# A change to a kernel

A Trainium2 kernel in raw Bass. Each change is traced through the code before it is run; then its result is given, and at the end why.

## The inputs

The reference program's inputs, by name, type and shape:

~~~text
L0_attn_x: float32 [2, 2048, 512]
L0_attn_Wq: float32 [512, 512]
L0_attn_Wkv: float32 [512, 128]
L0_attn_Wk: float32 [128, 512]
L0_attn_Wv: float32 [128, 512]
L0_attn_Wo: float32 [512, 512]
L0_ffn_gate_w: float32 [512, 32]
L0_ffn_w_gate: float32 [32, 512, 352]
L0_ffn_w_up: float32 [32, 512, 352]
L0_ffn_w_down: float32 [32, 352, 512]
L0_ffn_sw_gate: float32 [512, 704]
L0_ffn_sw_up: float32 [512, 704]
L0_ffn_sw_down: float32 [704, 512]
L1_attn_W_in: float32 [512, 1536]
L1_attn_b_in: float32 [1536]
L1_attn_W_out: float32 [512, 512]
L1_attn_b_out: float32 [512]
L1_attn_gamma: float32 [512]
L1_attn_beta: float32 [512]
L1_ffn_router_weight: float32 [8, 512]
L1_ffn_sh_gate: float32 [2048, 512]
L1_ffn_sh_up: float32 [2048, 512]
L1_ffn_sh_down: float32 [512, 2048]
L1_ffn_r_gate: float32 [256, 512]
L1_ffn_r_up: float32 [256, 512]
L1_ffn_r_down: float32 [512, 256]
~~~

## The kernel

This version passes the check below. Parts that the changes do not touch are left out, as marked.

~~~python
from contextlib import ExitStack
import concourse.bass as bass
import numpy as np
from concourse import mybir
ALU = mybir.AluOpType
ACT = mybir.ActivationFunctionType
AX = mybir.AxisListType
F32 = mybir.dt.float32
F32R = mybir.dt.float32r
I32 = mybir.dt.int32
U32 = mybir.dt.uint32
P = 128
D = 512
KC = D // P
B, S = 2, 2048
T = B * S
TILES = T // P
GT = 4
G = GT * P
GROUPS = T // G
# ... lines 21 to 28 left out
M = 352
MC = 3
MR = M - 2 * P
SH = 2 * M
SHB = 6
SHR = SH - 5 * P
# ... lines 35 to 38 left out
SIG_ONE = 16.6355
SIG_ZERO = -88.7
INTER, MOE_INTER = 2048, 256
# ... lines 42 to 47 stand in the diff
    def row(i, own_first):
        qi = i * P + np.arange(P)[:, None]
# ... lines 50 to 56 left out
def scope(nc, adopted=()):
    ctx, sems = ExitStack(), list(adopted)
# ... lines 59 to 66 left out
    sb = lambda name, shape, dt=F32: ctx.enter_context(nc.sbuf_tensor(name, shape, dt))
    ps = lambda name, shape, dt=F32: ctx.enter_context(nc.psum_tensor(name, shape, dt))
    return ctx, sb, ps, sem
def f(ap):
    return ap.bitcast(F32)
# ... lines 72 to 75 left out
class Chain:
    def __init__(self, eng, sem, base=0):
        self.eng, self.sem, self.base, self.n = eng, sem, base, 0
# ... lines 79 to 81 left out
    def wait(self):
        self.eng.wait_ge(self.sem, self.base + self.n)
# ... lines 84 to 98 left out
def phase_front(nc, env):
    ctx, sb, ps, sem = scope(nc)
# ... lines 101 to 115 left out
    with ctx:
# ... lines 117 to 140 left out
        before = sb("r_before", [P, P])
# ... lines 142 to 167 left out
        def released(eng, n):
            if items[n][0] == "V":
                eng.wait_ge(hi_done, act_count[n])
            else:
                eng.wait_ge(lo_done, dve_count[n])
# ... lines 173 to 189 left out
        def _(sp):
# ... lines 191 to 233 left out
            for b in range(2):
                sp.wait_ge(xn_out[b], 16 * (GROUPS // 2))
# ... lines 236 to 432 left out
        def _(pe):
# ... lines 434 to 463 left out
            for g in range(GROUPS):
                x2 = lambda c, t: [xT[g % 2][h][:, c, t] for h in range(2)]
# ... lines 466 to 501 left out
def phase_attend(nc, env):
    ctx, sb, ps, sem = scope(nc)
# ... lines 504 to 519 left out
    with ctx:
# ... lines 521 to 671 left out
        STEPS = range(N + 33 - NH)
# ... lines 673 to 999 left out
def phase_experts(nc, env):
    ctx, sb, ps, sem = scope(nc, (env.w0_in,))
    with ctx:
# ... lines 1003 to 1006 left out
        wd = [[sb(f"e_wd{i}{h}", [P, MC, D], F32R) for h in range(2)] for i in range(2)]
# ... lines 1008 to 1013 left out
        sg = sb("e_sg", [P, M])
        hv = sb("e_h", [P, M])
# ... lines 1016 to 1021 left out
        psU = ps("e_psU", [P, D])
# ... lines 1023 to 1033 left out
        gu_full, sg_ready, h_ready = sem("e_gu_full"), sem("e_sg_ready"), sem("e_h_ready")
# ... lines 1035 to 1038 left out
        def first_of(eng, e, most=MAXT, least=0):
# ... lines 1040 to 1142 left out
        def _(sp):
# ... lines 1144 to 1171 left out
            def finish(n, b):
                sp.dma_start(env.gu_raw0[:, :], env.wgu0[:, 0:2 * KC * P]).then_inc(env.gu0_in, 16)
                for h in range(2):
                    sp.dma_start(f(env.x0[h][:, :, :]), env.xT_d[h, 0]).then_inc(env.x0_in, 16)
            experts(sp, nothing, tile, ahead, load, finish)
        @block.tensor
        def _(pe):
            def turn_h(i):
                pe.wait_ge(h_ready, done(i))
# ... lines 1181 to 1193 left out
            def tile(i, b, old, j, part):
# ... lines 1195 to 1208 left out
                pe.wait_ge(h_ready, done(i - 1))
# ... lines 1210 to 1225 left out
        def _(act):
            def split(e, half, b, start, part):
                if part == 0:
                    act.wait_ge(w_in[b], 64 * (half + 1))
                if part < 2:
                    c = slice(2 * part, 2 * part + 2)
                    act.activation(gu[b][0][:, c, :, :], raw_gu[b][:, c, :, :], ACT.Copy).then_inc(w_hi, 1)
                else:
                    if start is not None:
                        act.wait_ge(y_full, done(start - 1))
                    act.activation(wd[b][0][:, :, :], raw_d[b][:, :, :], ACT.Copy).then_inc(w_hi, 1)
            def hi_h(i):
                act.wait_ge(y_full, done(i - 1))
                act.wait_ge(hT_full, done(i))
                act.activation(hT[0][:, :, :], psH[:, :, :], ACT.Copy).then_inc(hT_hi, 1)
            def weigh(i):
# ... lines 1242 to 1244 left out
                act.activation(yw[:, :], y[:, :], ACT.Copy, scale=ws[:, 0:1]).then_inc(yw_ready, 1)
            def tile(i, b, old, j, part):
                act.wait_ge(gu_full, done(i - 1))
                act.wait_ge(xT_full, done(i))
                act.activation(xT[0][:, :, :], psX[:, :, :], ACT.Copy).then_inc(xT_hi, 1)
# ... lines 1250 to 1255 left out
                act.wait_ge(h_ready, done(i - 1))
                act.activation(sg[:, :], psG[:, 0:M], ACT.Silu).then_inc(sg_ready, 1)
# ... lines 1258 to 1263 left out
        def _(dve):
# ... lines 1265 to 1283 left out
            def lo_h(i):
                dve.wait_ge(hT_hi, done(i))
                dve.tensor_tensor(hT[1][:, :, :], psH[:, :, :], f(hT[0][:, :, :]), ALU.subtract).then_inc(hT_split, 1)
# ... lines 1287 to 1290 left out
            def tile(i, b, old, j, part):
                dve.wait_ge(xT_hi, done(i))
                dve.tensor_tensor(xT[1][:, :, :], psX[:, :, :], f(xT[0][:, :, :]), ALU.subtract).then_inc(xT_split, 1)
# ... lines 1294 to 1298 left out
                dve.wait_ge(sg_ready, done(i))
                dve.wait_ge(hT_full, done(i - 1))
                dve.tensor_tensor(hv[:, :], sg[:, :], psU[:, 0:M], ALU.mult).then_inc(h_ready, 1)
# ... lines 1302 to 1306 left out
def phase_mix(nc, env):
    ctx, sb, ps, sem = scope(nc, (env.x0_in, env.gu0_in))
    NB = SHB
    STEPS = 3 * NB
    QS = GROUPS * NB
    XS = 8
    SUM_AT = 2
    GB = GROUPS // B
    ADD_AT = 27
# ... lines 1316 to 1324 stand in the diff
        hv = [sb(f"b_h{i}", [P, G]) for i in range(2)]
        h2 = [[sb(f"b_hT{i}{h}", [P, G], F32R) for h in range(2)] for i in range(2)]
        acc, s_in, x1 = (sb("c_" + n, [P, GT, D]) for n in ("acc", "s", "x1"))
# ... lines 1328 to 1352 left out
        psU = ps("b_psU", [P, G])
# ... lines 1354 to 1359 left out
        x2_in = [env.x0_in, sem("b_x2_in1")]
        gu_in = [env.gu0_in, sem("b_gu_in1")]
        wd_in = [sem(f"b_wd_in{i}") for i in range(2)]
        gu_hi, gu_split, wd_hi, wd_split = sem("b_gu_hi"), sem("b_gu_split"), sem("b_wd_hi"), sem("b_wd_split")
        g_full, u_full, d_done = sem("b_g_full"), sem("b_u_full"), sem("b_d_done")
        sg_ready, h_ready, h_hi, h_split = sem("b_sg"), sem("b_h"), sem("b_h_hi"), sem("b_h_split")
# ... lines 1366 to 1369 left out
        xn_ready, x_full, x_hi, x_split = sem("c_xn"), sem("c_x_full"), sem("c_x_hi"), sem("c_x_split")
# ... lines 1371 to 1380 left out
        f_full, b_out, centred, t_out = sem("i_full"), sem("i_b_out"), sem("i_centred"), sem("i_t_out")
        kept = [sem(f"i_kept{i}") for i in range(2)]
        i_hi, i_split = sem("i_hi"), sem("i_split")
# ... lines 1384 to 1390 stand in the diff
        def wgt(b, h, c, a, k):
# ... lines 1392 to 1401 stand in the diff
                    after = [(g, rel) for g, rel in ((it - 1, k), (it - 2, k + STEPS)) if 0 <= g < GROUPS]
                    yield (it if it < GROUPS else None), k, after
# ... lines 1404 to 1415 stand in the diff
            def x2_load(g):
                for h in range(2):
                    sp.dma_start(f(x2[g % 2][h][:, :, :]), env.xT_d[h, g]).then_inc(x2_in[g % 2], 16)
            gu_load(1)
            wd_load(0)
            wd_load(1)
            sp.dma_start(wr_raw[:, :, :], env.router_w.rearrange("(c p) n -> p c n", p=P)).then_inc(wr_in, 16)
            sp.wait_ge(gu_split, 1)
            gu_load(2)
            for g, k, after in steps():
# ... lines 1426 to 1437 stand in the diff
                    if g == 0 and k == 15:
                        sp.wait_ge(f_full, TURN)
                        sp.dma_start(s_in[:, :, :], groups(env.s_d)[0]).then_inc(s_loaded, 16)
                    if g == 1 and k == 0:
                        sp.wait_ge(f_full, TURN + KC)
                        sp.wait_ge(i_split, KC)
                        sp.dma_start(x1[:, :, :], groups(env.x)[0]).then_inc(x_in, 16)
# ... lines 1445 to 1448 left out
                for n, rel in after:
                    if n + 1 < GROUPS and rel == 6:
                        sp.wait_ge(x1_ready, GT * (n + 1))
                        sp.dma_start(acc[:, :, :], groups(env.acc_d[0:T, :])[n + 1]).then_inc(acc_in, 16)
                        sp.dma_start(s_in[:, :, :], groups(env.s_d)[n + 1]).then_inc(s_loaded, 16)
                    if n + 1 < GROUPS and rel == 15:
# ... lines 1455 to 1460 stand in the diff
                b = t % 2
                pool.wait_ge(trig_in[b], 16 * (t // 2 + 1))
# ... lines 1463 to 1486 left out
            pool.wait_ge(x2_in[0], 32)
# ... lines 1488 to 1497 left out
            for g, k, after in steps():
                for n, rel in after:
                    if rel == 5:
                        pool.wait_ge(x1_ready, GT * (n + 1))
                        pool.dma_start(groups(env.x1_d)[n], x1[:, :, :]).then_inc(x1_out, 16)
                    if (t := tile_at(n, rel, XS + 1)) is not None:
                        pool.wait_ge(x_split, t + 1)
                        for h in range(2):
                            pool.dma_start(env.xT1_d[h, t], f(xT[t % 2][h][:, :, :])).then_inc(xT_out[t % 2], 16)
                    if (t := tile_at(n, rel, XS + 4)) is not None:
                        rotate(t)
            for b in range(2):
                pool.wait_ge(xT_out[b], 32 * (TILES // 2))
            pool.wait_ge(x1_out, 16 * GROUPS)
        @block.tensor
# ... lines 1513 to 1523 stand in the diff
                    return
                elif q:
                    pe.wait_ge(h_ready, q)
                for c in range(KC):
                    if narrow(q):
                        ins = mm3(pe, psG[:, :], [wgt_both(q % 2, h, c) for h in range(2)],
                                  [x2[g % 2][h][:, c, :] for h in range(2)], c == 0, c == KC - 1)
                    else:
                        ins = mm3(pe, (psG, psU)[a][:, :], [wgt(q % 2, h, c, a, k) for h in range(2)],
                                  [x2[g % 2][h][:, c, :] for h in range(2)], c == 0, c == KC - 1)
                ins.then_inc((g_full, u_full)[a], 1)
            def down_of(q):
                g, m = divmod(q, NB)
                k = width(m)
                pe.wait_ge(h_split, q + 1)
# ... lines 1539 to 1545 left out
                ins.then_inc(d_done, 1)
# ... lines 1547 to 1572 left out
            def similar(b):
                pe.wait_ge(added, GT * GB * (b + 1))
                pe.wait_ge(kv_ready, 2 * min(GT * GB * (b + 1) + 1, TILES))
# ... lines 1576 to 1579 left out
            def fold(u):
                v = u - 2
                if BIAS <= v < MEAN:
                    pe.wait_ge(b_out, v + 1)
# ... lines 1584 to 1598 left out
                pe.wait_ge(centred, KC) if n < KC else pe.wait_ge(b_out, 1)
# ... lines 1600 to 1603 left out
            for g, k, after in steps():
                if g is not None and k % 3 < 2:
                    gate_up(g, k // 3, k % 3)
                elif k % 3 == 2 and g is not None and g * NB + k // 3:
# ... lines 1608 to 1613 stand in the diff
                for n, rel in after:
                    if (t := tile_at(n, rel, XS)) is not None:
                        turn(t)
                    if (t := tile_at(n, rel, XS + 2)) is not None:
# ... lines 1618 to 1621 left out
                    if rel == A_AT and n % GB == GB - 1:
                        similar(n // GB)
        @block.scalar
        def _(act):
            def gu_upper(q):
# ... lines 1627 to 1646 stand in the diff
                act.activation(h2[q % 2][0][0:k, :], hv[q % 2][0:k, :], ACT.Copy).then_inc(h_hi, 1)
            def gates(g):
# ... lines 1649 to 1659 left out
            def x_upper(t):
# ... lines 1661 to 1664 left out
                act.activation(xT[t % 2][0][:, :, :], psX[:, :, :], ACT.Copy).then_inc(x_hi, 1)
# ... lines 1666 to 1675 left out
            def fold_out(u):
                act.wait_ge(f_full, u + 1)
                if u < MEAN:
                    act.activation(bq if u == 0 else env.bkv[:, u - 1, :], fold_bank(u), ACT.Copy).then_inc(b_out, 1)
                elif u >= TURN:
# ... lines 1681 to 1683 left out
                    act.activation(xn[n % 2][:, :], fold_bank(u), ACT.Copy).then_inc(t_out, 1)
# ... lines 1685 to 1692 left out
            act.activation(env.wkv1[0][:, :, 2 * D:3 * CW], wr_raw[:, :, :], ACT.Copy).then_inc(wr_hi, 1)
            for g, k, after in steps():
                if g is not None:
                    m = k // 3
                    q = g * NB + m
                    if k % 3 == 0:
                        gate(q)
                    elif k % 3 == 1:
# ... lines 1701 to 1708 stand in the diff
                            fold_out(u)
                    if k in (14, 15):
                        fold_upper(2 * (k - 14))
                        fold_upper(2 * (k - 14) + 1)
                for n, rel in after:
# ... lines 1714 to 1729 left out
                    if rel == 25:
                        act.wait_ge(nn_ready, n + 1)
                        act.activation(rn[n % 2][:, :], nn[n % 2][:, :], ACT.Sqrt).then_inc(nroot_ready, 1)
        @block.vector
        def _(dve):
# ... lines 1735 to 1741 stand in the diff
                k = width(m)
                dve.wait_ge(wd_hi, m + 1)
# ... lines 1744 to 1758 stand in the diff
            def sums(g):
                dve.wait_ge(d_done, NB * (g + 1))
# ... lines 1761 to 1763 left out
            def residual(t):
# ... lines 1765 to 1771 left out
                dve.tensor_tensor(x1[:, j, :], s_in[:, j, :], x1[:, j, :], ALU.add).then_inc(x1_ready, 1)
# ... lines 1773 to 1804 left out
            def x_lower(t):
                dve.wait_ge(x_hi, t + 1)
# ... lines 1807 to 1812 left out
            def last_keys(t):
                dve.wait_ge(l_full, t + 1)
                if t == 0:
                    dve.wait_ge(b_out, 3)
# ... lines 1817 to 1852 left out
            def centre(a):
                dve.wait_ge(f_full, MEAN + a + 1)
                for k in range(KC):
                    dve.scalar_tensor_tensor(w[k][:, a, :], w[k][:, a, :], gamma[:, k:k + 1], fold_bank(MEAN + a),
                                             ALU.mult, ALU.subtract).then_inc(centred, 1)
            def fold_lower(k):
                dve.wait_ge(i_hi, k + 1)
                upper, lower = (env.wkv1[h][:, k, 0:2 * D].rearrange("p (a n) -> p a n", a=2) for h in range(2))
                dve.tensor_tensor(lower, w[k][:, 1:3, :], f(upper), ALU.subtract).then_inc(i_split, 1)
# ... lines 1862 to 1888 left out
            dve.tensor_tensor(env.wkv1[1][:, :, 2 * D:3 * CW], wr_raw[:, :, :], f(env.wkv1[0][:, :, 2 * D:3 * CW]),
                              ALU.subtract).then_inc(wr_split, 1)
            for g, k, after in steps():
                if g is not None:
                    m = k // 3
                    q = g * NB + m
                    if k % 3 == 1:
                        product(q)
                        if g == 0 and m + 1 < NB:
# ... lines 1898 to 1905 stand in the diff
                    if rel == SUM_AT:
                        sums(n)
                    if rel in (3, 4):
                        residual(GT * n + 2 * (rel - 3))
                        residual(GT * n + 2 * (rel - 3) + 1)
# ... lines 1911 to 1929 left out
                    if rel == A_AT and n % GB == GB - 1:
                        dve.wait_ge(a_full, n // GB + 1)
                        dve.tensor_copy(env.aparts[:, n // GB, :], psA).then_inc(a_used, 1)
def phase_last(nc, env):
    ctx, sb, ps, sem = scope(nc)
# ... lines 1935 to 1947 stand in the diff
        y = [sb(f"d_y{i}", [P, D]) for i in range(2)]
        cmb = sb("d_cmb", [P, G])
        x1 = sb("d_x1", [P, GT, D])
# ... lines 1951 to 1955 left out
        wqT = sb("m_wqT", [P, KC, D + P])
        a = sb("m_a", [P, B, KC])
        bout = sb("m_bout", [1, D])
# ... lines 1959 to 1965 left out
        psU = ps("d_psU", [P, G])
        psY = [ps(f"d_psY{i}", [P, D]) for i in range(GT)]
        psP = [ps(f"d_psP{i}", [P, D]) for i in range(2)]
        x2_in = [sem(f"d_x2_in{i}") for i in range(2)]
        gu_in = [sem(f"d_gu_in{i}") for i in range(2)]
        wd_in = [sem(f"d_wd_in{i}") for i in range(2)]
        gu_hi, gu_split, wd_hi, wd_split = sem("d_gu_hi"), sem("d_gu_split"), sem("d_wd_hi"), sem("d_wd_split")
        g_full, u_full, d_done = sem("d_g_full"), sem("d_u_full"), sem("d_d_done")
        sg_ready, h_ready, h_hi, h_split = sem("d_sg"), sem("d_h"), sem("d_h_hi"), sem("d_h_split")
        cmb_in = sem("d_cmb_in")
        x1_in, xn_ready, y_ready, res_ready = sem("d_x1_in"), sem("d_xn"), sem("d_y"), sem("d_res")
        out = [sem(f"d_out{j}") for j in range(GT)]
        wq_in, aw_in, bout_in, ready = sem("m_wq_in"), sem("m_aw_in"), sem("m_bout_in"), sem("m_ready")
# ... lines 1979 to 1983 left out
        groups = lambda d: d.rearrange("(g j p) d -> g p j d", p=P, j=GT)
# ... lines 1985 to 2005 left out
        def use_at(g, k, kind):
# ... lines 2007 to 2015 left out
            inside = {"tile": A_AT <= k < A_AT + 4 * GT, "matrix": M_AT <= k < M_AT + 3 * KC}
            return u if u in number and inside.get(kind, True) else None
        @block.sync
        def _(sp):
            def gu_load(q):
# ... lines 2021 to 2026 stand in the diff
                        sp.dma_start(f(x2[g % 2][h][:, :, j * P:(j + 1) * P]), env.xT1_d[h, GT * g + j])\
# ... lines 2028 to 2058 stand in the diff
                    sp.wait_ge(res_ready, GT * g)
                    sp.dma_start(x1[:, :, :], groups(env.x1_d)[g]).then_inc(x1_in, 16)
                if k == 6 and g and g % GB == 0:
                    for j in range(GT):
                        sp.wait_ge(out[j], 16 * g)
                    aw_load()
                if k == 36:
                    if g == 0:
                        sp.wait_ge(p_used, number["comb",] + 1)
# ... lines 2068 to 2074 stand in the diff
        def _(pool):
            pool.memset(ones[:, :], 1.0).then_inc(ready, 1)
            for t in range(TILES):
                pool.wait_ge(res_ready, t + 1)
                pool.dma_start(tiles(env.out)[t], res[:, t % GT, :]).then_inc(out[t % GT], 16)
            for j in range(GT):
                pool.wait_ge(out[j], 16 * GROUPS)
        @block.tensor
        def _(pe):
# ... lines 2084 to 2096 stand in the diff
                ins.then_inc((g_full, u_full)[a], 1)
            def down_of(q):
                g, m = divmod(q, NB)
                pe.wait_ge(h_split, q + 1)
# ... lines 2101 to 2107 left out
                ins.then_inc(d_done, 1)
# ... lines 2109 to 2111 left out
            def matrix(u):
                _, b, n = u
                if n == 0:
                    pe.wait_ge(scaled, b + 1)
                    pe.wait_ge(wq_in, 16)
# ... lines 2117 to 2120 left out
            def bias(u):
                if u[1] == 0:
                    pe.wait_ge(ready, 1)
                    pe.wait_ge(bout_in, 16)
# ... lines 2125 to 2127 left out
                pe.matmul(bank(u)[:, :], ones[:, :], bout[:, :], start=False, stop=True).then_inc(p_full, 1)
            def product(u):
                t = u[1]
                g, j = divmod(t, GT)
                if t % (GT * GB) == 0:
                    pe.wait_ge(p_used, number["matrix", g // GB, KC - 1] + 1)
                bank_free(u)
                for c in range(KC):
                    ins = mm3(pe, bank(u)[:, :], [x2[g % 2][h][:, c, j * P:(j + 1) * P] for h in range(2)],
                              [m2[h][:, c, :] for h in range(2)], c == 0, c == KC - 1)
# ... lines 2138 to 2144 stand in the diff
                    down_of(QS - 1)
                if (u := use_at(g, k, "matrix")) is not None:
# ... lines 2147 to 2149 left out
                if (u := use_at(g, k, "comb")) is not None:
                    pe.wait_ge(combined, 1)
                    bank_free(u)
                    pe.transpose(bank(u)[0:TILES, 0:P], comb[:, :], env.ident[:, :]).then_inc(p_full, 1)
                if (u := use_at(g, k, "tile")) is not None:
                    product(u)
# ... lines 2156 to 2178 stand in the diff
                    if GT * g + j >= 2:
                        act.wait_ge(res_ready, GT * g + j - 1)
                    act.activation(y[j % 2][:, :], psY[j][:, :], ACT.Silu).then_inc(y_ready, 1)
            def normed(t):
                if t % GT == 0:
                    act.wait_ge(x1_in, 16 * (t // GT + 1))
                if t >= 2:
# ... lines 2186 to 2205 stand in the diff
                if (u := use_at(g, k, "matrix")) is not None:
                    _, b, n = u
                    act.wait_ge(p_full, number[u] + 1)
# ... lines 2209 to 2215 stand in the diff
                    normed(u[1])
        @block.vector
        def _(dve):
            c = Chain(dve, step)
            def do(ins):
# ... lines 2221 to 2227 stand in the diff
                dve.wait_ge(wd_hi, m + 1)
                dve.tensor_tensor(wd[1][:, m, :], wd_raw[m % 2][:, :], f(wd[0][:, m, :]), ALU.subtract)\
# ... lines 2230 to 2238 stand in the diff
                    do(ins)
                    dve.wait_ge(cmb_in, 16 * (g + 1))
                    ins = dve.tensor_tensor(hv[q % 2][:, :], hv[q % 2][:, :], cmb[:, :], ALU.mult)
# ... lines 2242 to 2248 stand in the diff
            def scale(b):
                dve.wait_ge(aw_in, 16 * (b + 1))
# ... lines 2251 to 2259 stand in the diff
                dve.wait_ge(exped, 1)
                do(dve.tensor_scalar(w0[:, :], e[:, :], 1.0, None, ALU.add))
# ... lines 2262 to 2275 left out
            def finish(t):
                j = t % GT
                dve.wait_ge(y_ready, t + 1)
# ... lines 2279 to 2286 stand in the diff
                if g is not None:
# ... lines 2288 to 2307 stand in the diff
                    dve.tensor_tensor(m2[1][:, u[2], :], bank(u)[:, :], f(m2[0][:, u[2], :]), ALU.subtract)\
                       .then_inc(p_used, 1)
# ... lines 2310 to 2312 left out
                if (u := use_at(g, k, "comb")) is not None:
                    dve.wait_ge(p_full, number[u] + 1)
                    dve.tensor_copy(rows[:, :], bank(u)[0:TILES, 0:P]).then_inc(p_used, 1)
                if (u := use_at(g, k, "tile")) is not None:
                    projected(u)
def program(nc, env):
    dram = lambda name, shape, dt=F32: nc.dram_tensor(name, shape, dt, kind="Internal").ap()
    env.xn_d = dram("xn_d", [T + P, D])
    env.qk_d = dram("qk_d", [2, 2, D, T])
    env.v_d = dram("v_d", [T, NH * HD])
    env.xT_d = dram("xT_d", [2, GROUPS, P, KC, G])
    env.ids_d = dram("ids_d", [MAXT * P, 2])
    env.s_d = dram("s_d", [T, D])
    env.acc_d = dram("acc_d", [T + P, D])
    env.x1_d = dram("x1_d", [T, D])
    env.xT1_d = dram("xT1_d", [2, TILES, P, KC, P])
    env.wqT_d = dram("wqT_d", [P, KC, D + P])
    env.comb_d = dram("comb_d", [TILES, P])
    ctx = ExitStack()
    with ctx:
        sb = lambda name, shape, dt=F32: ctx.enter_context(nc.sbuf_tensor(name, shape, dt))
        env.ident = sb("ident", [P, P])
# ... lines 2335 to 2344 stand in the diff
                env.ids = sb0("ids", [P, MAXT], I32)
                env.wslot = sb0("wslot", [P, MAXT])
                env.first = sb0("first", [P, E + 4], I32)
                env.pos = sb0("pos", [P, TILES, E])
                env.cnt = sb0("cnt", [P, E, TILES])
# ... lines 2350 to 2353 left out
                env.wexp = sb0("wexp", [P, TILES, TOPK])
                env.tokid = sb0("tokid", [P, TILES])
                phase_front(nc, env)
                env.raw_gu0 = sb0("e_rawgu0", [P, KC, 2, M])
                env.raw_d0 = sb0("e_rawd0", [P, MC, D])
# ... lines 2359 to 2366 stand in the diff
        phase_last(nc, env)
_INS = ["x", "Wq", "Wkv", "Wk", "Wv", "Wo", "gate_w", "w_gate", "w_up", "w_down", "wgu0", "down0", "mask",
        "W_in", "b_in", "W_out", "b_out", "gamma", "beta", "router_w", "wgu1", "down1", "trig"]
# ... lines 2370 to 2403 left out
    env, arrays, aps = Env(), {}, {}
# ... lines 2405 to 2408 left out
    env.out = nc.dram_tensor("out", (T, D), F32, kind="ExternalOutput").ap()
    env.x, env.Wq, env.Wkv, env.Wk, env.Wv, env.Wo = (aps[n] for n in _INS[:6])
    env.gate_w, env.w_gate, env.w_up, env.w_down, env.wgu0, env.down0, env.mask = (aps[n] for n in _INS[6:13])
    env.W_in, env.b_in, env.W_out, env.b_out, env.gamma, env.beta = (aps[n] for n in _INS[13:19])
    env.router_w, env.wgu1, env.down1, env.trig = (aps[n] for n in _INS[19:])
# ... lines 2414 to 2416 left out
~~~

## The check

Each version is built for the chip and then run in the instruction-level simulator with its race detector on. The run must end, and the outputs must be finite and agree with the reference within bounds. A version can fail by a data race, a semaphore race, a deadlock, NaN or inf, wrong values, a read of memory that it has not written, or a refusal by the build. The simulator fills memory that was never written with NaN and refuses most reads of bytes that still belong to an earlier tile.

## Change 1, to the kernel above

~~~diff
--- before.py
+++ after.py
@@ -42,6 +42,7 @@
 FB = (INTER + MOE_INTER) // P
 NROUTED = 8
 RH = D // 4
+EARLY = 8
 class Env:
     pass
 def mask_table():
@@ -1316,9 +1317,9 @@
     A_AT = ADD_AT + GT
     CW = (2 * D + NROUTED) // 3
     with ctx:
+        wd = env.wd0
         x2 = [env.x0, [sb(f"b_x1{h}", [P, KC, G], F32R) for h in range(2)]]
-        wd = [sb(f"b_wd{h}", [P, NB, D], F32R) for h in range(2)]
-        wd_raw = [sb(f"b_wd_raw{i}", [P, D]) for i in range(2)]
+        wd_raw, h1 = env.wd_raw, env.h1
         gu = [[sb(f"b_gu{i}{h}", [P, 2 * KC * P], F32R) for h in range(2)] for i in range(2)]
         gu_raw = [env.gu_raw0, sb("b_gu_raw1", [P, 2 * KC * P])]
         sg = [sb(f"b_sg{i}", [P, G]) for i in range(2)]
@@ -1384,7 +1385,12 @@
         block = ctx.enter_context(nc.Block())
         tiles = lambda d: d.rearrange("(i p) d -> i p d", p=P)
         groups = lambda d: d.rearrange("(g j p) d -> g p j d", p=P, j=GT)
-        width = lambda m: P if m < NB - 1 else SHR
+        narrow = lambda q: q < QS and q % NB == NB - 1
+        width = lambda q: SHR if narrow(q) else P
+        GATE = {2: 0, 5: 1, 9: 2, 13: 3, 17: 4, 21: 5, 24: 6, 26: 7}
+        UP = {3: 0, 6: 1, 11: 2, 15: 3, 19: 4, 23: 5, 25: 6, 27: 7}
+        UPPER = {4: 2, 7: 3, 12: 4, 16: 5, 20: 6, 24: 7}
+        LOWER = {7: 2, 9: 3, 12: 4, 16: 5, 20: 6, 24: 7}
         BIAS, MEAN, TURN = 0, 3, 6
         FOLD_AT = {10: (0, 1), 11: (2, 3), 12: (4,), 13: (5,), 14: (6,), 15: (7, 8), 16: (9,), 17: (10,)}
         fold_bank = lambda u: psK[:, :] if u % 2 else psX[:, :, :].rearrange("p c k -> p (c k)")
@@ -1392,10 +1398,9 @@
             return gu[b][h][:, (2 * c + a) * k:(2 * c + a + 1) * k]
         def wgt_both(b, h, c):
             return gu[b][h][:, 2 * c * SHR:2 * (c + 1) * SHR]
-        narrow = lambda q: q % NB == NB - 1
         gate_rows = lambda q: slice(SHR, 2 * SHR) if narrow(q) else slice(0, P)
         def multiplied(eng, q):
-            eng.wait_ge(g_full, q + 1) if narrow(q) else eng.wait_ge(u_full, q + 1 - (q + 1) // NB)
+            eng.wait_ge(g_full, q + 1) if narrow(q) else eng.wait_ge(u_full, q + 1 - min((q + 1) // NB, GROUPS))
         def steps():
             for it in range(GROUPS + 2):
                 for k in range(STEPS):
@@ -1404,12 +1409,26 @@
         def tile_at(g, rel, first):
             j, rest = divmod(rel - first, 4)
             return GT * g + j if rest == 0 and 0 <= j < GT else None
+        def tail_at(g, after):
+            return next((rel for n, rel in after if n == GROUPS - 1), None) if g is None else None
         @block.sync
         def _(sp):
             def gu_load(q):
-                n = 2 * KC * width(q % NB)
+                if q >= QS:
+                    sp.dma_start(gu_raw[q % 2][:, :], env.wgu1[q - QS].rearrange("p c a k -> p (c a k)"))\
+                      .then_inc(gu_in[q % 2], 16)
+                    return
+                n = 2 * KC * width(q)
                 sp.dma_start(gu_raw[q % 2][:, 0:n], env.wgu0[:, (q % NB) * 2 * KC * P:(q % NB) * 2 * KC * P + n])\
                   .then_inc(gu_in[q % 2], 16)
+            def late_loads():
+                multiplied(sp, (GROUPS - 1) * NB - 1)
+                sp.wait_ge(x_hi, GT + 2)
+                for j in range(GT):
+                    for h in range(2):
+                        sp.dma_start(f(x2[0][h][:, :, j * P:(j + 1) * P]), env.xT1_d[h, j]).then_inc(x2_in[0], 16)
+                for m in range(2):
+                    sp.dma_start(wd_raw[m][:, :], env.down1[m * P:(m + 1) * P, :]).then_inc(wd_in[m], 16)
             def wd_load(m):
                 k = width(m)
                 sp.dma_start(wd_raw[m % 2][0:k, :], env.down0[m * P:m * P + k, :]).then_inc(wd_in[m % 2], 16)
@@ -1426,12 +1445,14 @@
                 if g is not None:
                     m = k // 3
                     q = g * NB + m
-                    if k % 3 == 0 and q + 3 < QS:
+                    if k % 3 == 0:
                         sp.wait_ge(gu_split, q + 2)
                         gu_load(q + 3)
                     if g == 0 and k % 3 == 2 and m + 2 < NB:
                         sp.wait_ge(wd_split, m + 1)
                         wd_load(m + 2)
+                    if g == GROUPS - 1 and k == 3:
+                        late_loads()
                     if g == 0 and k == 13:
                         sp.wait_ge(f_full, MEAN)
                         sp.dma_start(acc[:, :, :], groups(env.acc_d[0:T, :])[0]).then_inc(acc_in, 16)
@@ -1455,6 +1476,12 @@
                         sp.wait_ge(x1_out, 16 * (n + 1))
                         sp.wait_ge(xn_ready, GT * (n + 1))
                         sp.dma_start(x1[:, :, :], groups(env.x)[n + 1]).then_inc(x_in, 16)
+            for q in range(QS + 3, QS + EARLY + 1):
+                sp.wait_ge(gu_split, q - 1)
+                gu_load(q)
+            sp.wait_ge(gu_in[0], 16 * ((QS + EARLY) // 2 + 1))
+            for m in range(2):
+                sp.wait_ge(wd_in[m], 16 * (NB // 2 + 1))
         @block.gpsimd
         def _(pool):
             def rotate(t):
@@ -1513,11 +1540,11 @@
         def _(pe):
             def gate_up(g, m, a):
                 q = g * NB + m
-                k = width(m)
+                k = width(q)
                 if a == 0:
                     pe.wait_ge(gu_split, q + 1)
                     if m == 0:
-                        pe.wait_ge(x2_in[g % 2], 32 * (g // 2 + 1))
+                        pe.wait_ge(x2_in[g % 2], 32 * (g // 2 + (1 if g < GROUPS else GT)))
                     if q:
                         pe.wait_ge(h_ready if narrow(q - 1) else sg_ready, q)
                 elif narrow(q):
@@ -1608,6 +1635,11 @@
                     down_of(g * NB + k // 3 - 1)
                 elif k == 2 and g is None and after and after[0] == (GROUPS - 1, 2):
                     down_of(QS - 1)
+                s = tail_at(g, after)
+                if s in GATE:
+                    gate_up(GROUPS, GATE[s], 0)
+                if s in UP:
+                    gate_up(GROUPS, UP[s], 1)
                 if g == 0:
                     for u in FOLD_AT.get(k, ()):
                         fold(u)
@@ -1627,20 +1659,20 @@
                 act.wait_ge(gu_in[q % 2], 16 * (q // 2 + 1))
                 if q >= 2:
                     multiplied(act, q - 2)
-                n = 2 * KC * width(q % NB)
+                n = 2 * KC * width(q)
                 act.activation(gu[q % 2][0][:, 0:n], gu_raw[q % 2][:, 0:n], ACT.Copy).then_inc(gu_hi, 1)
             def wd_upper(m):
                 k = width(m)
                 act.wait_ge(wd_in[m % 2], 16 * (m // 2 + 1))
                 act.activation(wd[0][0:k, m, :], wd_raw[m % 2][0:k, :], ACT.Copy).then_inc(wd_hi, 1)
             def gate(q):
-                k = width(q % NB)
+                k = width(q)
                 act.wait_ge(g_full, q + 1)
                 if q >= 2:
                     act.wait_ge(h_ready, q - 1)
                 act.activation(sg[q % 2][0:k, :], psG[gate_rows(q), :], ACT.Silu).then_inc(sg_ready, 1)
             def h_upper(q):
-                k = width(q % NB)
+                k = width(q)
                 act.wait_ge(h_ready, q + 1)
                 if q >= 2:
                     act.wait_ge(d_done, q - 1)
@@ -1701,8 +1733,13 @@
                         h_upper(q)
                         if g == 0 and m + 1 < NB:
                             wd_upper(m + 1)
-                    elif q + 2 < QS:
+                    else:
                         gu_upper(q + 2)
+                s = tail_at(g, after)
+                if s in GATE:
+                    gate(QS + GATE[s])
+                if s in UPPER:
+                    gu_upper(QS + UPPER[s])
                 if g == 0:
                     for u in FOLD_AT.get(k, ()):
                         if not MEAN <= u < TURN:
@@ -1735,7 +1772,7 @@
             c = Chain(dve, step)
             def gu_lower(q):
                 dve.wait_ge(gu_hi, q + 1)
-                n = 2 * KC * width(q % NB)
+                n = 2 * KC * width(q)
                 dve.tensor_tensor(gu[q % 2][1][:, 0:n], gu_raw[q % 2][:, 0:n], f(gu[q % 2][0][:, 0:n]), ALU.subtract)\
                    .then_inc(gu_split, 1)
             def wd_lower(m):
@@ -1744,15 +1781,19 @@
                 dve.tensor_tensor(wd[1][0:k, m, :], wd_raw[m % 2][0:k, :], f(wd[0][0:k, m, :]), ALU.subtract)\
                    .then_inc(wd_split, 1)
             def product(q):
-                k = width(q % NB)
+                k = width(q)
                 dve.wait_ge(sg_ready, q + 1)
                 multiplied(dve, q)
+                if q >= QS:
+                    dve.wait_ge(d_done, QS)
+                    dve.tensor_tensor(h1[:, q - QS, :], sg[q % 2][:, :], psU[:, :], ALU.mult).then_inc(h_ready, 1)
+                    return
                 if q >= 2:
                     dve.wait_ge(h_split, q - 1)
                 up = psG if narrow(q) else psU
                 dve.tensor_tensor(hv[q % 2][0:k, :], sg[q % 2][0:k, :], up[0:k, :], ALU.mult).then_inc(h_ready, 1)
             def h_lower(q):
-                k = width(q % NB)
+                k = width(q)
                 dve.wait_ge(h_hi, q + 1)
                 dve.tensor_tensor(h2[q % 2][1][0:k, :], hv[q % 2][0:k, :], f(h2[q % 2][0][0:k, :]), ALU.subtract)\
                    .then_inc(h_split, 1)
@@ -1898,8 +1939,12 @@
                             wd_lower(m + 1)
                     elif k % 3 == 2:
                         h_lower(q)
-                        if q + 2 < QS:
-                            gu_lower(q + 2)
+                        gu_lower(q + 2)
+                s = tail_at(g, after)
+                if s in UP:
+                    product(QS + UP[s])
+                if s in LOWER:
+                    gu_lower(QS + LOWER[s])
                 if g == 0:
                     fold(k)
                 for n, rel in after:
@@ -1935,13 +1980,15 @@
     NB = FB
     STEPS = 3 * NB
     QS = GROUPS * NB
-    M_AT, C_AT, COMB_AT, A_AT = 12, 24, 26, 30
+    M_AT, C_AT, COMB_AT, A_AT = 15, 27, 28, 30
+    NF = EARLY
     with ctx:
-        x2 = [[sb(f"d_x{i}{h}", [P, KC, G], F32R) for h in range(2)] for i in range(2)]
+        x2 = [env.x0, [sb(f"d_x1{h}", [P, KC, G], F32R) for h in range(2)]]
+        h1 = env.h1
         wd = [sb(f"d_wd{h}", [P, NB, D], F32R) for h in range(2)]
-        wd_raw = [sb(f"d_wd_raw{i}", [P, D]) for i in range(2)]
+        wd_raw = env.wd_raw
         gu = [[sb(f"d_gu{i}{h}", [P, KC, 2, P], F32R) for h in range(2)] for i in range(2)]
-        gu_raw = [sb(f"d_gu_raw{i}", [P, KC, 2, P]) for i in range(2)]
+        gu_raw = [env.gu_raw0[:, :].rearrange("p (c a k) -> p c a k", c=KC, a=2), sb("d_gu_raw1", [P, KC, 2, P])]
         sg = [sb(f"d_sg{i}", [P, G]) for i in range(2)]
         hv = [sb(f"d_h{i}", [P, G]) for i in range(2)]
         h2 = [[sb(f"d_hT{i}{h}", [P, G], F32R) for h in range(2)] for i in range(2)]
@@ -2021,6 +2068,16 @@
                 sp.dma_start(gu_raw[q % 2][:, :, :, :], env.wgu1[q % NB]).then_inc(gu_in[q % 2], 16)
             def wd_load(m):
                 sp.dma_start(wd_raw[m % 2][:, :], env.down1[m * P:(m + 1) * P, :]).then_inc(wd_in[m % 2], 16)
+            def first_load(k):
+                if k == 0:
+                    aw_load()
+                if k == 3:
+                    sp.dma_start(wqT[:, :, :], env.wqT_d).then_inc(wq_in, 16)
+                    sp.dma_start(bout[:, :], env.b_out.unsqueeze(0)).then_inc(bout_in, 16)
+                if k == 6:
+                    gu_load(NF + 1)
+                if k == 9:
+                    sp.dma_start(x1[:, :, :], groups(env.x1_d)[0]).then_inc(x1_in, 16)
             def x2_load(g):
                 for j in range(GT):
                     for h in range(2):
@@ -2028,31 +2085,24 @@
                           .then_inc(x2_in[g % 2], 16)
             def aw_load():
                 sp.dma_start(aw[:, :, :], env.W_out.rearrange("(c p) n -> p c n", p=P)).then_inc(aw_in, 16)
-            gu_load(0)
-            x2_load(0)
-            gu_load(1)
-            wd_load(0)
-            wd_load(1)
-            aw_load()
-            sp.dma_start(wqT[:, :, :], env.wqT_d).then_inc(wq_in, 16)
-            sp.dma_start(bout[:, :], env.b_out.unsqueeze(0)).then_inc(bout_in, 16)
-            sp.dma_start(x1[:, :, :], groups(env.x1_d)[0]).then_inc(x1_in, 16)
-            sp.wait_ge(gu_split, 1)
-            gu_load(2)
             for g, k, _ in steps():
                 if g is None:
                     continue
                 m = k // 3
                 q = g * NB + m
-                if k % 3 == 0 and q + 3 < QS:
-                    sp.wait_ge(gu_split, q + 2)
+                if g == 0:
+                    first_load(k)
+                if k % 3 == 0 and NF <= q + 1 and q + 3 < QS:
+                    sp.wait_ge(gu_split, q + 2 - NF)
                     gu_load(q + 3)
                 if g == 0 and k % 3 == 2 and m + 2 < NB:
                     sp.wait_ge(wd_split, m + 1)
                     wd_load(m + 2)
-                if k == 3 and g + 1 < GROUPS:
+                if k == (3 if g else 3 * NF + 3) and g + 1 < GROUPS:
+                    if g == 0:
+                        sp.wait_ge(h_split, NF)
                     if g:
-                        sp.wait_ge(u_full, g * NB)
+                        sp.wait_ge(u_full, g * NB - NF)
                         sp.wait_ge(p_full, number["tile", GT * g - 1] + 1)
                     x2_load(g + 1)
                 if k == 9 and g:
@@ -2068,7 +2118,7 @@
                         sp.dma_start(env.comb_d, rows[:, :]).then_inc(comb_out, 16)
                         sp.wait_ge(comb_out, 16)
                     if g:
-                        sp.wait_ge(h_ready, g * NB)
+                        sp.wait_ge(h_ready, g * NB - NF)
                     sp.dma_start(cmb[:, :], env.comb_d.rearrange("(g j) t -> g (j t)", j=GT)[g]
                                  .unsqueeze(0).to_broadcast([P, G])).then_inc(cmb_in, 16)
         @block.gpsimd
@@ -2084,13 +2134,13 @@
             def gate_up(g, m, a):
                 q = g * NB + m
                 if a == 0:
-                    pe.wait_ge(gu_split, q + 1)
+                    pe.wait_ge(gu_split, q + 1 - NF)
                     if m == 0:
-                        pe.wait_ge(x2_in[g % 2], 32 * GT * (g // 2 + 1))
-                    if q:
-                        pe.wait_ge(sg_ready, q)
-                elif q:
-                    pe.wait_ge(h_ready, q)
+                        pe.wait_ge(x2_in[g % 2], 32 * GT * ((g + 1) // 2))
+                    if q > NF:
+                        pe.wait_ge(sg_ready, q - NF)
+                elif q > NF:
+                    pe.wait_ge(h_ready, q - NF)
                 for c in range(KC):
                     ins = mm3(pe, (psG, psU)[a][:, :], [gu[q % 2][h][:, c, a, :] for h in range(2)],
                               [x2[g % 2][h][:, c, :] for h in range(2)], c == 0, c == KC - 1)
@@ -2138,7 +2188,8 @@
                 ins.then_inc(p_full, 1)
             for g, k, before in steps():
                 if g is not None and k % 3 < 2:
-                    gate_up(g, k // 3, k % 3)
+                    if g * NB + k // 3 >= NF:
+                        gate_up(g, k // 3, k % 3)
                 elif k % 3 == 2 and g is not None and g * NB + k // 3:
                     down_of(g * NB + k // 3 - 1)
                 elif k == 2 and g is None:
@@ -2156,23 +2207,26 @@
         @block.scalar
         def _(act):
             def gu_upper(q):
-                act.wait_ge(gu_in[q % 2], 16 * (q // 2 + 1))
-                if q >= 2:
-                    act.wait_ge(u_full, q - 1)
+                if q > NF:
+                    act.wait_ge(gu_in[q % 2], 16 * ((q - NF) // 2 + q % 2))
+                if q >= NF + 2:
+                    act.wait_ge(u_full, q - 1 - NF)
                 act.activation(gu[q % 2][0][:, :, :, :], gu_raw[q % 2][:, :, :, :], ACT.Copy).then_inc(gu_hi, 1)
             def wd_upper(m):
-                act.wait_ge(wd_in[m % 2], 16 * (m // 2 + 1))
+                if m >= 2:
+                    act.wait_ge(wd_in[m % 2], 16 * (m // 2))
                 act.activation(wd[0][:, m, :], wd_raw[m % 2][:, :], ACT.Copy).then_inc(wd_hi, 1)
             def gate(q):
-                act.wait_ge(g_full, q + 1)
-                if q >= 2:
-                    act.wait_ge(h_ready, q - 1)
+                act.wait_ge(g_full, q + 1 - NF)
+                if q >= NF + 2:
+                    act.wait_ge(h_ready, q - 1 - NF)
                 act.activation(sg[q % 2][:, :], psG[:, :], ACT.Silu).then_inc(sg_ready, 1)
             def h_upper(q):
-                act.wait_ge(h_ready, q + 1)
+                if q >= NF:
+                    act.wait_ge(h_ready, q + 1 - NF)
                 if q >= 2:
                     act.wait_ge(d_done, q - 1)
-                act.activation(h2[q % 2][0][:, :], hv[q % 2][:, :], ACT.Copy).then_inc(h_hi, 1)
+                act.activation(h2[q % 2][0][:, :], h1[:, q, :] if q < NF else hv[q % 2][:, :], ACT.Copy).then_inc(h_hi, 1)
             def gates(g):
                 act.wait_ge(d_done, NB * (g + 1))
                 for j in range(GT):
@@ -2186,20 +2240,19 @@
                     act.wait_ge(xn_used, t - 1)
                 act.activation(xn[t % 2][:, :], x1[:, t % GT, :], ACT.Identity, bias=env.stat[:, t, 1:2],
                                scale=env.stat[:, t, 0:1]).then_inc(xn_ready, 1)
-            gu_upper(0)
-            gu_upper(1)
             wd_upper(0)
             for g, k, before in steps():
                 if g is not None:
                     m = k // 3
                     q = g * NB + m
                     if k % 3 == 0:
-                        gate(q)
+                        if q >= NF:
+                            gate(q)
                     elif k % 3 == 1:
                         h_upper(q)
                         if g == 0 and m + 1 < NB:
                             wd_upper(m + 1)
-                    elif q + 2 < QS:
+                    elif NF <= q + 2 < QS:
                         gu_upper(q + 2)
                 if k == 2 and before is not None:
                     gates(before)
@@ -2209,7 +2262,7 @@
                     if n == 0 and b:
                         act.wait_ge(p_full, number["tile", GT * GB * b - 1] + 1)
                     act.activation(m2[0][:, n, :], bank(u)[:, :], ACT.Copy).then_inc(m_hi, 1)
-                if g == 0 and k == 7:
+                if g == 0 and k == 13:
                     act.wait_ge(diff, 1)
                     act.activation(e[:, :], e[:, :], ACT.Exp).then_inc(exped, 1)
                 if (u := use_at(g, k, "tile")) is not None:
@@ -2221,7 +2274,7 @@
                 c(ins)
                 c.wait()
             def gu_lower(q):
-                dve.wait_ge(gu_hi, q + 1)
+                dve.wait_ge(gu_hi, q + 1 - NF)
                 dve.tensor_tensor(gu[q % 2][1][:, :, :, :], gu_raw[q % 2][:, :, :, :], f(gu[q % 2][0][:, :, :, :]),
                                   ALU.subtract).then_inc(gu_split, 1)
             def wd_lower(m):
@@ -2230,9 +2283,9 @@
                    .then_inc(wd_split, 1)
             def product(q):
                 g, m = divmod(q, NB)
-                dve.wait_ge(sg_ready, q + 1)
-                dve.wait_ge(u_full, q + 1)
-                if q >= 2:
+                dve.wait_ge(sg_ready, q + 1 - NF)
+                dve.wait_ge(u_full, q + 1 - NF)
+                if q >= NF + 2:
                     dve.wait_ge(h_split, q - 1)
                 ins = dve.tensor_tensor(hv[q % 2][:, :], sg[q % 2][:, :], psU[:, :], ALU.mult)
                 if routed(m):
@@ -2242,7 +2295,7 @@
                 ins.then_inc(h_ready, 1)
             def h_lower(q):
                 dve.wait_ge(h_hi, q + 1)
-                dve.tensor_tensor(h2[q % 2][1][:, :], hv[q % 2][:, :], f(h2[q % 2][0][:, :]), ALU.subtract)\
+                dve.tensor_tensor(h2[q % 2][1][:, :], h1[:, q, :] if q < NF else hv[q % 2][:, :], f(h2[q % 2][0][:, :]), ALU.subtract)\
                    .then_inc(h_split, 1)
             def similarity():
                 do(dve.tensor_scalar(a[:, :, :], env.aparts[:, :, :], 0.5, 0.5, ALU.mult, ALU.add))
@@ -2251,9 +2304,11 @@
                 for n in range(KC):
                     ins = dve.tensor_scalar(aw[:, n, :], aw[:, n, :], a[:, b, n:n + 1], None, ALU.mult)
                 ins.then_inc(scaled, 1)
-            def choose():
-                for t in range(TILES):
+            def choose(part):
+                for t in range(part * GROUPS, (part + 1) * GROUPS):
                     c(dve.max(v8[:, t, :], env.logits1[:, t, :]))
+                if part + 1 < GT:
+                    return
                 c.wait()
                 dve.tensor_tensor(e[:, :], v8[:, :, 1], v8[:, :, 0], ALU.subtract).then_inc(diff, 1)
             def combine():
@@ -2279,8 +2334,6 @@
                 dve.wait_ge(xn_used, t + 1)
                 do(dve.tensor_tensor(res[:, j, :], res[:, j, :], y[j % 2][:, :], ALU.mult))
                 dve.tensor_tensor(res[:, j, :], res[:, j, :], x1[:, j, :], ALU.add).then_inc(res_ready, 1)
-            gu_lower(0)
-            gu_lower(1)
             wd_lower(0)
             similarity()
             for g, k, before in steps():
@@ -2288,20 +2341,21 @@
                     m = k // 3
                     q = g * NB + m
                     if k % 3 == 1:
-                        product(q)
+                        if q >= NF:
+                            product(q)
                         if g == 0 and m + 1 < NB:
                             wd_lower(m + 1)
                     elif k % 3 == 2:
                         h_lower(q)
-                        if q + 2 < QS:
+                        if NF <= q + 2 < QS:
                             gu_lower(q + 2)
                 if before is not None and 2 <= k < 2 + GT:
                     finish(GT * before + k - 2)
                 if g is not None and g % GB == 0 and k == 10:
                     scale(g // GB)
-                if g == 0 and k == 5:
-                    choose()
-                if g == 0 and k == 8:
+                if g == 0 and k in (3, 6, 9, 12):
+                    choose(k // 3 - 1)
+                if g == 0 and k == 16:
                     combine()
                 if (u := use_at(g, k, "matrix")) is not None:
                     dve.wait_ge(m_hi, KC * u[1] + u[2] + 1)
@@ -2335,10 +2389,9 @@
         env.stat = sb("stat", [P, TILES, 3])
         env.aparts = sb("aparts", [P, B, KC])
         env.logits1 = sb("logits1", [P, TILES, NROUTED])
-        with ExitStack() as early:
-            sbe = lambda name, shape, dt=F32: early.enter_context(nc.sbuf_tensor(name, shape, dt))
-            env.x0 = [sbe(f"b_x0{h}", [P, KC, G], F32R) for h in range(2)]
-            env.gu_raw0 = sbe("b_gu_raw0", [P, 2 * KC * P])
+        env.x0 = [sb(f"b_x0{h}", [P, KC, G], F32R) for h in range(2)]
+        env.gu_raw0 = sb("b_gu_raw0", [P, 2 * KC * P])
+        if True:
             env.x0_in, env.gu0_in = nc.alloc_semaphore("b_x2_in0"), nc.alloc_semaphore("b_gu_in0")
             with ExitStack() as routed:
                 sb0 = lambda name, shape, dt=F32: routed.enter_context(nc.sbuf_tensor(name, shape, dt))
@@ -2359,8 +2412,12 @@
                 env.w0_in = nc.alloc_semaphore("e_w_in0")
                 phase_attend(nc, env)
                 phase_experts(nc, env)
+            env.wd_raw = [sb(f"late_wd_raw{i}", [P, D]) for i in range(2)]
+            with nc.sbuf_tensor("late_h", [P, EARLY, G], F32) as env.h1:
+                pass
             with ExitStack() as similar:
                 sb0 = lambda name, shape, dt=F32: similar.enter_context(nc.sbuf_tensor(name, shape, dt))
+                env.wd0 = [sb0(f"b_wd{h}", [P, SHB, D], F32R) for h in range(2)]
                 env.wkv1 = [sb0(f"wkv1{h}", [P, KC, 2 * D + NROUTED], F32R) for h in range(2)]
                 env.bkv = sb0("bkv", [P, 2, D])
                 phase_mix(nc, env)
~~~

### Trace

1. Hunks in order.
- `EARLY = 8` is new.
- phase_mix takes `wd`, `wd_raw`, `h1` from env.
- `width`/`narrow` now take q; tables GATE, UP, UPPER, LOWER; `multiplied` is capped by `min(..., GROUPS)`; `tail_at` is new.
- SP in mix: `gu_load` for q >= QS, `late_loads` (x2[0], wd_raw), end loop of loads and closing waits.
- PE, ACT and DVE in mix: gate, up, product and weight splitting for q = 48..55, with `h1` as product output.
- phase_last: `x2[0]`, `wd_raw`, `gu_raw[0]`, `h1` are inherited; M_AT, C_AT, COMB_AT move; `first_load` is added; initial loads and splits are removed; g/u/gu/h_ready counts shift by NF = 8; `choose` comes in four parts; exp moves to k 13 and combine to k 16.
- program: x0 and gu_raw0 live to the end; `late_wd_raw`; `late_h` is allocated and released at once; wd0 is first in `similar`.

2. Does `h1` own its bytes? `with nc.sbuf_tensor("late_h", [P, EARLY, G], F32) as env.h1: pass` releases 8*512*4 = 16384 B per partition. The next allocation, `b_wd{h}`, is 2 * 6*512*4 = 24576 B, so with stack placement `h1` covers wd0[0] and 4096 B of wd0[1]. In mix, product for q >= QS has `dve.wait_ge(d_done, QS)`. One d_done per `down_of`, 48 in all, so every reader of wd has completed before the first h1 write. The writers of wd were in g == 0, ahead of those readers. No later mix access touches wd.

3. In phase_last the first allocations are d_x10 and d_x11, 2 * 4*512*4 = 16384 B, exactly h1's bytes. Who writes them first? Only `x2_load(1)`, moved to `k == 3 * NF + 3` = 27 behind `sp.wait_ge(h_split, NF)`. h_split 8 follows `h_lower(7)`, which followed h_hi 8, so ACT and DVE have both read h1[:, 0..7, :]. wd and later tensors lie beyond h1. The overlay is ordered. Block ends lie between the two phases; their details are among the left-out parts of the library, but the inherited ident, stat and logits1 cross the same way.

4. Space. In mix, 24576 B of wd and 4096 B of wd_raw move outward without growth. In last, x0 (16384 B), gu_raw0 and wd_raw replace d_x0*, d_gu_raw0 and d_wd_raw* of equal size. Nothing grows, and h1 reserves nothing.

5. Gate-weight loads in mix. The main loop issues `gu_load(q + 3)` up to q = 47, so 50. The end loop issues 51..56, each after `gu_split >= q - 1`, which is the split of q-2, the previous holder of that raw buffer. ACT `gu_upper` runs to 49 in the loop, then UPPER gives 50..55; LOWER the same. Number 56 stays raw in gu_raw0. `gu_in[0]` gets even q from 0 to 56, 29 loads; the closing wait is 16*((48+8)//2+1) = 16*29. `gu_in[1]`'s last, 55, is waited on by ACT: 16*28, odd 1..55 = 28 loads. Both exact.

6. u_full counts. Narrow q skip u_full. `multiplied(q)` at q = 48: 49 - min(8, 8) = 41, which is 40 wide ones plus this one. At q = 53: 54 - min(9, 8) = 46, right; without the cap it would be 45. `gu_upper(49)` waits `multiplied(47)`, narrow, so g_full 48. Right.

7. x2[0] late load. `late_loads` at g = 7, k = 3 waits `multiplied(sp, 41)`: g_full 42, the last gate and up matmul of group 6. TensorE completes matmuls in program order (the Trainium skill, TensorE page), so x2[0] is free. x2_in[0] has 4 * 32 = 128 from groups 0, 2, 4, 6 and 8 * 16 = 128 more, 256; PE waits 32*(8//2 + 4) = 256. Are xT1_d tiles 0..3 in DRAM? The wait is x_hi >= 6. Before ACT can overwrite xT[0] for t = 4 and xT[1] for t = 5, the DMAs of tiles 2 and 3 must be through; that guard is in left-out lines of `x_upper`. It is required by the two-buffer reuse in the passing code, and 6 is the value that implies it for all four tiles. The DMA page asks for the completion semaphore before a dependent DMA, and this chain carries it.

8. wd_raw late load: wd_in[m] has 3 loads each, then one more; closing wait 16*(6//2+1) = 64 = 4*16. The old readers finished in group 0; SP has waited gu_split 44 by then, and DVE increments this long after `wd_lower(5)`.

9. Could the tail deadlock? `tail_at` gives s = 0..17 at it = 8 and 18..35 at it = 9, covering 27.
- s = 2: PE runs `down_of(47)`, then gate 48: gu_split 49 came at q = 46, and h_ready 48 from `product(47)`. ACT follows with g_full 49.
- s = 3: up 48 waits h_ready 48; product 48 waits sg 49, u_full 41 and d_done 48, all from s <= 3.
- s = 4: upper 50 needs up 48 (s 3) and load 50. s = 7: lower 50, upper 51 (up 49 at s 6). s = 9: gate 50 needs split 51 from s 7; LOWER 51 follows.
- s = 12: upper and lower 52 need up 50 at s 11; load 52 needs split 51. Gate 51 at s 13 needs split 52 from s 9.
- s = 20: upper and lower 54 need up 52 at s 19. Gate 54 at s 24 needs split 55, done at 20. Upper and lower 55 at s 24 need up 53 at s 23. Gate 55 at s 26 needs split 56; up and product 55 at s 27.
Every edge goes to an earlier step or to a queue earlier in the same step. SP's printed `after` waits require n+1 < GROUPS and rel 6 or 15, so they end in it = 7 and do not hold loads 51..56.

10. PSUM and sg in the tail: psU for q+1 waits h_ready q+1, psG waits sg_ready, and gate waits h_ready q-1 before rewriting sg[q%2]. For q = 48 the predecessor is narrow with its up half in psG, and PE waits h_ready there. All guarded.

11. phase_last counts. `gu_load(9)` at k = 6. At q = 7, SP waits gu_split 1 and loads 10 into gu_raw0, whose block 8 has just been split. `gu_upper`: q = 9 waits 16*(0+1), q = 10 16*(1+0), q = 11 16*(1+1), matching the loads. u_full q-1-NF at q = 10 is 1, block 8. Last q = 143: gu_in[1] 16*(67+1) = 68 loads, odd 9..143 = 68. h_ready and sg_ready start with block 8; h_hi, h_split and d_done count from 0 and are left unshifted. `product` at q = 10 waits h_split 9, block 8's reader. x2_in: g = 1 needs 128 on [1], g = 2 needs 128 on [0], g = 3 256; one load each. x2_load(2) waits u_full 18-8 = 10, group 0's blocks 8..17.

12. wd in last: m = 0, 1 preloaded; m = 2 waits 16*1, the first load on that semaphore. Right.

13. Are the early blocks routed? For routed blocks product multiplies by cmb. cmb is loaded at k = 36 after the transposed combination, and INTER/P = 16 blocks come before the MOE_INTER ones. Blocks 0..7 need no cmb.

14. Moved small work. `choose(0..3)` at k 3, 6, 9, 12 covers t = 0..31; `diff` at 12, exp on ACT at 13, combine at 16, comb transpose at 28. `scale` at k 10 waits aw_in from k 0; matrices run k 15..26, wqT from k 3; tiles start at 30 with x1 from k 9. The body of `use_at` and the numbering are left out; the inside ranges use the same constants and keep their order.

15. Operands: `gu_raw[0]` as a 4-D view of gu_raw0 matches "p c a k -> p (c a k)". h1[:, q, :] is a [128, 512] float32 slice read by ACT and DVE, legal for both.

16. Weighing. No fault is found. The riskiest access is the write of released `h1` over live wd0, then x2[1] over h1; `dve.wait_ge(d_done, QS)` and `sp.wait_ge(h_split, NF)` close them. Left-out guards (`x_upper`, the allocator's placement) carry the remaining doubt. The forecast is that the version passes.

Verdict before the run: it passes the check (chance of passing: 84 in 100).

### Result

The version passed the check.

## Why change 1 passed

A near version failed with a data race:

~~~text
RaceCondition: Single-core race (core 0)
READ(wkv10) without proper synchronization with prior op WRITE(late_h) which is DVE instruction #3460, but this READ is only synchronized with DVE instructions through #3459.
Prior Instruction I-23401 : DVE TensorTensor wait:S[b_d_done]>=48 out=[dt.float32@late_h_set:[[4096, 128], [1, 512]]] in=[dt.float32@b_sg0_set:[[512, 128], [1, 512]], dt.float32@b_psU_set:[[512, 128], [1, 512]]] op=AluOpType.mult  update:S[b_h]++1
[cut]
~~~

From that version to this one:

~~~diff
--- before.py
+++ after.py
@@ -1318,5 +1318,5 @@
     CW = (2 * D + NROUTED) // 3
     with ctx:
-        wd = [sb(f"b_wd{h}", [P, NB, D], F32R) for h in range(2)]
+        wd = env.wd0
         x2 = [env.x0, [sb(f"b_x1{h}", [P, KC, G], F32R) for h in range(2)]]
         wd_raw, h1 = env.wd_raw, env.h1
@@ -2418,4 +2418,5 @@
             with ExitStack() as similar:
                 sb0 = lambda name, shape, dt=F32: similar.enter_context(nc.sbuf_tensor(name, shape, dt))
+                env.wd0 = [sb0(f"b_wd{h}", [P, SHB, D], F32R) for h in range(2)]
                 env.wkv1 = [sb0(f"wkv1{h}", [P, KC, 2 * D + NROUTED], F32R) for h in range(2)]
                 env.bkv = sb0("bkv", [P, 2, D])
~~~

The riskiest access is the early product, `h1[:, q - QS, :]`, written by DVE during the tail. `late_h` is released at once, so its 8 × 512 × 4 = 16384 B per partition belong to whatever is allocated next. Here that is `env.wd0`: two tensors of 12288 B, 24576 B in all, so `h1` covers the first and 4096 B of the second. Those weights are last read by `down_of(47)`, and `dve.wait_ge(d_done, QS)` holds the first write until all 48 have completed. Later `sp.wait_ge(h_split, NF)` holds `x2_load(1)`, which reuses the bytes.

In the near version `wd` was allocated inside phase_mix, so `env.wkv1` came first after the release. `wkv10` has 4 × 1032 × 4 = 16512 B and contained the whole of `h1`. The message shows that pair: a DVE product into `late_h`, with `S[b_d_done]>=48`, and an unordered READ of `wkv10`. The count for the down projection says nothing about the later readers of `wkv10`, which the tail still uses; the reader is likely a PE matmul, as its line is cut. The line `env.wd0 = [sb0(f"b_wd{h}", ...)` before `env.wkv1` makes the wait fit the bytes. The rule comes from the code and the message: a wait protects reused bytes only if it covers their last readers, by counting them or through work that follows them.

The trace in hindsight. The forecast was right. Step 2 decided it: it placed `h1` on wd0 and closed the write with `d_done` 48; step 3 closed the reuse by x2[1]. Several steps lean on unprinted matter. Steps 2 and 3 assume that a released allocation is handed out again from the same place; the near run confirms this for `late_h` and `wkv10`. Step 7 infers the guard in `x_upper`. Step 13 guesses from block counts that blocks 0..7 are not routed, while `routed` is not printed; the passing values settle that for this run. The pass also settles the tail deadlock and the shifted counts in the simulator. A chip run was not run.

To carry over. When a buffer is released at once and written later over its successors, list by allocation order and bytes which tensors lie under it, and check that the wait before the first write covers the last reader of each of them.
